# A change to a kernel

A Trainium2 kernel in Tile for eight cores. Each change is traced through the code before it is run; then its result is given, and at the end why.

## The reference

~~~python
import numpy as np
import jax
import jax.numpy as jnp
def _softmax(x, axis=-1):
    return jax.nn.softmax(x, axis=axis)
def _gelu(x):
    return jax.nn.gelu(x, approximate=True)
def _silu(x):
    return jax.nn.silu(x)
def _sigmoid(x):
    return jax.nn.sigmoid(x)
def _layernorm(x, axis=-1, eps=1e-05):
    m = jnp.mean(x, axis=axis, keepdims=True)
    v = jnp.var(x, axis=axis, keepdims=True)
    return (x - m) / jnp.sqrt(v + eps)
def _scatter_add(tgt, idx, src, axis=0):
    return tgt.at[idx].add(src)
def _segment_sum(src, seg, n):
    return jax.ops.segment_sum(src, seg, n)
kernel_name = 'mk_sandwich_d1_jaxref_r4_343e3b'
def setup_float32(seed: int=0):
    np.random.seed(seed)
    _w = jnp.asarray
    def _L0_attn_setup():
        import jax, jax.numpy as jnp
        import numpy as np
        H = 16
        G = 4
        THETA = 10000.0
        def _rope(x, cos, sin):
            x0 = x[..., ::2]
            x1 = x[..., 1::2]
            r0 = x0 * cos - x1 * sin
            r1 = x0 * sin + x1 * cos
            return jnp.stack([r0, r1], axis=-1).reshape(x.shape)
        key = jax.random.key(0)
        ks = jax.random.split(key, 5)
        B, S, D = (2, 512, 256)
        return {'x': jax.random.normal(ks[0], (B, S, D), jnp.float32), 'Wq': jax.random.normal(ks[1], (D, D), jnp.float32) * 0.02, 'Wk': jax.random.normal(ks[2], (D, D // G), jnp.float32) * 0.02, 'Wv': jax.random.normal(ks[3], (D, D // G), jnp.float32) * 0.02, 'Wo': jax.random.normal(ks[4], (D, D), jnp.float32) * 0.02}
    _L0_attn_in = _L0_attn_setup()
    def _L0_ffn_setup():
        import jax, jax.numpy as jnp
        import numpy as np
        THRESH_FACTOR = 0.7
        def ternary_quantize(w):
            delta = THRESH_FACTOR * jnp.mean(jnp.abs(w))
            return jnp.where(w > delta, 1.0, jnp.where(w < -delta, -1.0, 0.0)).astype(w.dtype)
        key = jax.random.key(0)
        k1, k2, k3 = jax.random.split(key, 3)
        B, S, D_IN, D_OUT = (8, 1024, 256, 256)
        inp = {'input': jax.random.normal(k1, (B, S, D_IN), dtype=jnp.float32), 'weight': jax.random.normal(k2, (D_OUT, D_IN), dtype=jnp.float32) * (1.0 / np.sqrt(D_IN)), 'alpha': jnp.ones((1,), dtype=jnp.float32), 'bias': jax.random.normal(k3, (D_OUT,), dtype=jnp.float32) * (1.0 / np.sqrt(D_IN))}
        return inp
    _L0_ffn_in = _L0_ffn_setup()
    _d = {'L0_attn_x': _L0_attn_in['x'], 'L0_attn_Wq': _L0_attn_in['Wq'], 'L0_attn_Wk': _L0_attn_in['Wk'], 'L0_attn_Wv': _L0_attn_in['Wv'], 'L0_attn_Wo': _L0_attn_in['Wo'], 'L0_ffn_weight': _L0_ffn_in['weight'], 'L0_ffn_alpha': _L0_ffn_in['alpha'], 'L0_ffn_bias': _L0_ffn_in['bias']}
    _x0 = _d['L0_attn_x']
    _d['L0_attn_x'] = jax.random.normal(jax.random.fold_in(jax.random.key(0), 1), (8, 1024, 256), dtype=_x0.dtype)
    del _x0
    return _d
def reference_float32(L0_attn_x, L0_attn_Wq, L0_attn_Wk, L0_attn_Wv, L0_attn_Wo, L0_ffn_weight, L0_ffn_alpha, L0_ffn_bias):
    def _L0_attn_ref(x, Wq, Wk, Wv, Wo):
        import jax, jax.numpy as jnp
        import numpy as np
        H = 16
        G = 4
        THETA = 10000.0
        def _rope(x, cos, sin):
            x0 = x[..., ::2]
            x1 = x[..., 1::2]
            r0 = x0 * cos - x1 * sin
            r1 = x0 * sin + x1 * cos
            return jnp.stack([r0, r1], axis=-1).reshape(x.shape)
        B, S, D = x.shape
        hd = D // H
        Hkv = H // G
        q = x @ Wq
        k = x @ Wk
        v = x @ Wv
        k = jnp.repeat(k.reshape(B, S, Hkv, hd), G, axis=2)
        v = jnp.repeat(v.reshape(B, S, Hkv, hd), G, axis=2)
        inv = 1.0 / THETA ** (jnp.arange(0, D, 2, dtype=jnp.float32) / D)
        ang = jnp.arange(S, dtype=jnp.float32)[:, None] * inv[None, :]
        q = _rope(q, jnp.cos(ang)[None], jnp.sin(ang)[None])
        angk = ang[:, :hd // 2]
        k = _rope(k, jnp.cos(angk)[None, :, None, :], jnp.sin(angk)[None, :, None, :])
        q = q.reshape(B, S, H, hd).transpose(0, 2, 1, 3)
        k = k.transpose(0, 2, 1, 3)
        v = v.transpose(0, 2, 1, 3)
        scores = jnp.einsum('bhqd,bhkd->bhqk', q, k) / jnp.sqrt(jnp.float32(D))
        p = jax.nn.softmax(scores, axis=-1)
        o = jnp.einsum('bhqk,bhkd->bhqd', p, v)
        o = o.transpose(0, 2, 1, 3).reshape(B, S, D)
        return o @ Wo
    def _L0_ffn_ref(input, weight, alpha, bias):
        import jax, jax.numpy as jnp
        import numpy as np
        THRESH_FACTOR = 0.7
        def ternary_quantize(w):
            delta = THRESH_FACTOR * jnp.mean(jnp.abs(w))
            return jnp.where(w > delta, 1.0, jnp.where(w < -delta, -1.0, 0.0)).astype(w.dtype)
        w_ternary = ternary_quantize(weight)
        w_eff = w_ternary * alpha
        out = jnp.einsum('bsd,od->bso', input, w_eff) + bias
        return out
    x = L0_attn_x
    x = x + _layernorm(_L0_attn_ref(_layernorm(x, axis=-1), L0_attn_Wq, L0_attn_Wk, L0_attn_Wv, L0_attn_Wo), axis=-1)
    x = x + _layernorm(_L0_ffn_ref(_layernorm(x, axis=-1), L0_ffn_weight, L0_ffn_alpha, L0_ffn_bias), axis=-1)
    return x
_drawn_inputs = setup_float32
def setup_float32(seed=0):
    import zlib
    import numpy as np
    out = dict(_drawn_inputs(seed))
    spreads = {}
    factors = {'L0_attn_Wq': 3.738, 'L0_attn_Wk': 3.697, 'L0_ffn_bias': 8.0}
    for name, (base, spread) in spreads.items():
        noise = np.random.default_rng([zlib.crc32(name.encode()), seed]).standard_normal(out[name].shape)
        drawn = base * np.exp(spread * noise) if base else spread * noise
        out[name] = jnp.asarray(drawn.astype(out[name].dtype))
    for name, factor in factors.items():
        out[name] = (out[name] * factor).astype(out[name].dtype)
    return out
def setup_inputs():
    return {k: jnp.asarray(v).astype(jnp.bfloat16) for k, v in setup_float32(0).items()}
def reference(**inputs):
    out = reference_float32(**{k: v.astype(jnp.float32) for k, v in inputs.items()})
    return jax.tree.map(lambda v: v.astype(jnp.bfloat16), out)
~~~

## The kernel

This version passes the check below.

~~~python
import numpy as np
import ml_dtypes
from concourse import mybir
from concourse.libnrt import PhysicalAddress
from concourse.replica_groups import get_dma_mask_from_physical, logical_to_physical_core_id
B, S, D = 8, 1024, 256
H, G, HKV, HD = 16, 4, 4, 16
NT = 8
CHUNKS = [(0, 2), (2, 4), (4, 6), (6, 7), (7, 8)]
LAG = 1
NARM = 512
BOUND = 60.0
AF = mybir.ActivationFunctionType
ALU = mybir.AluOpType
AX = mybir.AxisListType
def input_shard_spec():
    return {"L0_attn_x": (("core_a", "core_b", "hbm"), None, None)}
def _tables():
    inv = (1.0 / np.power(np.float32(10000.0), np.arange(0, D, 2, dtype=np.float32) / np.float32(D))).astype(np.float32)
    tok = np.arange(S).reshape(128, NT).T.reshape(-1)
    ang = (tok.astype(np.float32)[:, None] * inv[None, :]).astype(np.float32).astype(np.float64)
    cos, sin = np.cos(ang), np.sin(ang)
    sign = np.where(np.arange(HD) % 2 == 0, -1.0, 1.0)
    q = np.zeros((128, HKV, S))
    for g in range(HKV):
        for hh in range(G):
            f = (g * G + hh) * (HD // 2) + np.arange(HD) // 2
            q[hh * 32:hh * 32 + 16, g] = cos[:, f].T
            q[hh * 32 + 16:hh * 32 + 32, g] = (sin[:, f] * sign[None, :]).T
    k = np.zeros((128, S))
    f = np.arange(HD) // 2
    for g in range(HKV):
        k[g * 16:g * 16 + 16] = cos[:, f].T
        k[64 + g * 16:64 + g * 16 + 16] = (sin[:, f] * sign[None, :]).T
    rep = np.zeros((128, HKV, 128))
    for g in range(HKV):
        for c in range(128):
            rep[g * 16 + c % 16, g, c] = 1.0
            rep[64 + g * 16 + c % 16, g, c] = 1.0
    bf = ml_dtypes.bfloat16
    return q.astype(bf), k.astype(bf), rep.astype(bf), np.eye(128).astype(bf)
def kernel(tc, ins, outs):
    nc = tc.nc
    bf, f32 = mybir.dt.bfloat16, mybir.dt.float32
    qtab_np, ktab_np, rep_np, id_np = _tables()
    qtab_d = nc.inline_tensor(qtab_np, name="qtab")
    ktab_d = nc.inline_tensor(ktab_np, name="ktab")
    rep_d = nc.inline_tensor(rep_np, name="rep")
    id_d = nc.inline_tensor(id_np, name="ident")
    x_d = ins["L0_attn_x"]
    out_d = outs[0]
    groups = [list(range(8))]
    ET = mybir.EngineType
    PE, DVE, ACT, POOL = ET.PE, ET.DVE, ET.Activation, ET.Pool
    import contextlib
    with contextlib.ExitStack() as es:
        cst = es.enter_context(tc.sbuf_pool(name="cst", bufs=1))
        wb = es.enter_context(tc.sbuf_pool(name="wb", bufs=2))
        wk = es.enter_context(tc.sbuf_pool(name="wk", bufs=4))
        pp = es.enter_context(tc.sbuf_pool(name="pp", bufs=12))
        sp = es.enter_context(tc.psum_pool(name="sp", bufs=2))
        avp = es.enter_context(tc.psum_pool(name="avp", bufs=1))
        mp = es.enter_context(tc.psum_pool(name="mp", bufs=1))
        x_sb = cst.tile([128, NT, D], bf, name="x_sb")
        xv = x_d[0].rearrange("(p t) d -> p t d", p=128)
        ident = cst.tile([128, 128], bf, name="ident")
        wk_raw = cst.tile([128, 2, 64], bf, name="wk_raw")
        wq_raw = cst.tile([128, 2, D], bf, name="wq_raw")
        ktab = cst.tile([128, S], bf, name="ktab_sb")
        rep = cst.tile([128, HKV, 128], bf, name="rep_sb")
        qtab = cst.tile([128, HKV, S], bf, name="qtab_sb")
        wv = cst.tile([128, 2, 64], bf, name="wv")
        wo = cst.tile([128, 2, D], bf, name="wo")
        fw = cst.tile([128, 2, D], bf, name="fw")
        bias = cst.tile([128, D], bf, name="bias")
        alpha = cst.tile([128, 1], bf, name="alpha")
        warm = cst.tile([128, 1], f32, name="warm")
        eps = cst.tile([128, 1], f32, name="eps")
        nc.vector.memset(eps[:], 1e-5)
        def wview(k):
            return ins[k][:, :].rearrange("(j p) n -> p j n", p=128)
        c0 = CHUNKS[0][1] * 128
        nc.scalar.dma_start(out=wk_raw[:], in_=wview("L0_attn_Wk"))
        nc.scalar.dma_start(out=wq_raw[:], in_=wview("L0_attn_Wq"))
        nc.scalar.activation(warm[:], eps[:], AF.Sqrt)
        nc.gpsimd.dma_start(out=ident[:], in_=id_d[:])
        nc.sync.dma_start(out=x_sb[:, 0:2], in_=xv[:, 0:2])
        nc.sync.dma_start(out=x_sb[:, 2:4], in_=xv[:, 2:4])
        nc.sync.dma_start(out=ktab[:], in_=ktab_d[:])
        nc.sync.dma_start(out=rep[:], in_=rep_d[:])
        nc.sync.dma_start(out=qtab[:, 0, 0:c0], in_=qtab_d[:, 0, 0:c0])
        nc.sync.dma_start(out=x_sb[:, 4:6], in_=xv[:, 4:6])
        nc.sync.dma_start(out=x_sb[:, 6:8], in_=xv[:, 6:8])
        nc.sync.dma_start(out=wv[:], in_=wview("L0_attn_Wv"))
        nc.sync.dma_start(out=qtab[:, 1:, 0:c0], in_=qtab_d[:, 1:, 0:c0])
        nc.sync.dma_start(out=qtab[:, :, c0:], in_=qtab_d[:, :, c0:])
        nc.sync.dma_start(out=wo[:], in_=wview("L0_attn_Wo"))
        nc.sync.dma_start(out=fw[:], in_=wview("L0_ffn_weight"))
        nc.sync.dma_start(out=bias[:], in_=ins["L0_ffn_bias"][None, :].to_broadcast([128, D]))
        nc.sync.dma_start(out=alpha[:], in_=ins["L0_ffn_alpha"][None, :].to_broadcast([128, 1]))
        nhalf = cst.tile([128, 8], f32, name="nhalf")
        nc.vector.memset(nhalf[:], -0.5)
        vext = cst.tile([128, NT, HKV, 17], bf, name="vext")
        nc.vector.memset(vext[:, :, :, 16:17], 1.0)
        onesm = cst.tile([128, 128], f32, name="onesm")
        nc.vector.memset(onesm[:], 0.7 / (D * D))
        wkk = cst.tile([128, 2, 2, 64], bf, name="wkk")
        wqq = [cst.tile([128, 2, G, 2, HD], bf, name=f"wqq{g}") for g in range(HKV)]
        def stack_k():
            nc.gpsimd.tensor_copy(wkk[:, :, 0], wk_raw[:])
            for e in range(2):
                nc.gpsimd.tensor_copy(wkk[:, :, 1].rearrange("p j (c e) -> p j c e", e=2)[:, :, :, e],
                                      wk_raw[:].rearrange("p j (c e) -> p j c e", e=2)[:, :, :, 1 - e])
        def stack_q(g):
            for j in range(2):
                wq_v = wq_raw[:, j, g * 64:(g + 1) * 64].rearrange("p (h c) -> p h c", c=HD)
                nc.gpsimd.tensor_copy(wqq[g][:, j, :, 0], wq_v)
                for e in range(2):
                    nc.gpsimd.tensor_copy(wqq[g][:, j, :, 1].rearrange("p h (c e) -> p h c e", e=2)[:, :, :, e],
                                          wq_v.rearrange("p h (c e) -> p h c e", e=2)[:, :, :, 1 - e])
        xnT = cst.tile([128, 2, S], bf, name="xnT")
        krep = cst.tile([128, HKV, S], bf, name="krep")
        qrot = cst.tile([128, HKV, S], bf, name="qrot")
        def bank(big, dt, shape):
            n = int(np.prod(shape))
            per = 512 if dt == f32 else 1024
            if big == 2:
                t = avp.tile([128, per], dt, name="av")
            elif big:
                t = sp.tile([128, 3 * per], dt, name="s_ps")
            else:
                t = mp.tile([128, per], dt, name="m_ps")
            v = t[:, 0:n]
            if len(shape) == 2:
                v = v.rearrange("p (a b) -> p a b", a=shape[0])
            if len(shape) == 3:
                v = v.rearrange("p (a b c) -> p a b c", a=shape[0], b=shape[1])
            return v
        def rstd_act(mv, n, nm):
            sd = wk.tile([128, n], f32, name=f"sd{nm}")
            nc.scalar.activation(sd[:], mv[:, :, 1], AF.Sqrt, bias=eps[:, 0:1])
            r = wk.tile([128, n], f32, name=f"r{nm}")
            nc.vector.reciprocal(r[:], sd[:])
            return r
        def rstd_pool(mv, n, nm):
            ve = wk.tile([128, n], f32, name=f"ve{nm}")
            nc.gpsimd.tensor_scalar(ve[:], mv[:, :, 1], 1e-5, 1.0, ALU.add, ALU.mult)
            r = wk.tile([128, n], f32, name=f"rp{nm}")
            nc.gpsimd.tensor_tensor(r[:], ve[:], nhalf[:, 0:n], ALU.pow)
            return r
        def stats(srcs, nm):
            n = len(srcs)
            st = wk.tile([128, n, 6], f32, name=f"st_{nm}")
            mv = wk.tile([128, n, 2], f32, name=f"mv_{nm}")
            for i, s in enumerate(srcs):
                nc.vector.bn_stats(st[:, i], s)
            for i, s in enumerate(srcs):
                nc.vector.bn_aggr(mv[:, i], st[:, i])
            return mv
        def q_proj(g, t0, t1, big=False):
            n = (t1 - t0) * 128
            cs = slice(t0 * 128, t1 * 128)
            q_ps = bank(big, f32, [n])
            for j in range(2):
                nc.tensor.matmul(q_ps, lhsT=wqq[g][:, j].rearrange("p h a c -> p (h a c)"),
                                 rhs=xnT[:, j, cs], start=j == 0, stop=j == 1)
            nc.vector.tensor_tensor(qrot[:, g, cs], q_ps, qtab[:, g, cs], ALU.mult)
        kp = cst.tile([128, S], bf, name="kp")
        def k_rep(g, t0, t1, act, big):
            cs = slice(t0 * 128, t1 * 128)
            kr_ps = bank(big, f32, [(t1 - t0) * 128])
            nc.tensor.matmul(kr_ps, lhsT=rep[:, g], rhs=kp[:, cs], start=True, stop=True)
            if act:
                nc.scalar.copy(krep[:, g, cs], kr_ps)
            else:
                nc.vector.tensor_copy(krep[:, g, cs], kr_ps)
        def v_proj(t0, n):
            v_ps = bank(0, f32, [n, 64])
            for i in range(n):
                t = t0 + i
                for j in range(2):
                    nc.tensor.matmul(v_ps[:, i], lhsT=xnT[:, j, t * 128:(t + 1) * 128], rhs=wv[:, j], start=j == 0, stop=j == 1)
            nc.vector.tensor_copy(vext[:, t0:t0 + n, :, 0:16], v_ps.rearrange("p t (g c) -> p t g c", g=HKV))
        xc = cst.tile([128, NT, D], f32, name="xc")
        mvs = {}
        fr = {}
        mv_of, r_of = {}, {}
        FB = {0: 1, 2: 2, 4: 0, 6: 2}
        def f_st(t0, tiles=(0, 1)):
            if 0 in tiles:
                fr[t0] = wk.tile([128, 2, 6], f32, name=f"st_x{t0}")
            for i in tiles:
                nc.vector.bn_stats(fr[t0][:, i], x_sb[:, t0 + i])
        def f_ag(t0):
            mv = cst.tile([128, 2, 2], f32, name=f"mv_x{t0}")
            for i in range(2):
                nc.vector.bn_aggr(mv[:, i], fr[t0][:, i])
                mvs[t0 + i] = mv[:, i, 0:1]
            fr[t0] = rstd_pool(mv, 2, f"x{t0}")
            for i in range(2):
                mv_of[t0 + i], r_of[t0 + i] = mv[:, i, 1:2], fr[t0][:, i:i + 1]
        def f_xn(t0):
            fr[t0] = [fr[t0]]
            for i in range(2):
                t = t0 + i
                xn = wk.tile([128, D], bf, name="xn")
                nc.vector.tensor_scalar(xn[:], x_sb[:, t], mvs[t], fr[t0][0][:, i:i + 1], ALU.subtract, ALU.mult)
                fr[t0].append(xn)
        def f_first():
            mv = cst.tile([128, 2, 2], f32, name="mv_x0")
            sds = []
            fr[0] = [None]
            for t in range(2):
                st = wk.tile([128, 6], f32, name=f"st_x0{t}")
                nc.vector.bn_stats(st[:], x_sb[:, t])
                nc.vector.bn_aggr(mv[:, t], st[:])
                mvs[t] = mv[:, t, 0:1]
                sd = wk.tile([128, 1], f32, name=f"sdx0{t}")
                nc.scalar.activation(sd[:], mv[:, t, 1:2], AF.Sqrt, bias=eps[:, 0:1])
                sds.append(sd)
            nc.scalar.activation(warm[:], sds[1][:], AF.Exp)
            for t in range(2):
                r = wk.tile([128, 1], f32, name=f"rx0{t}")
                nc.vector.reciprocal(r[:], sds[t][:])
                xn = wk.tile([128, D], bf, name="xn")
                nc.vector.tensor_scalar(xn[:], x_sb[:, t], mvs[t], r[:, 0:1], ALU.subtract, ALU.mult)
                fr[0].append(xn)
        def f_tr(t0):
            xT_ps = bank(FB[t0], bf, [2, 256])
            for i in range(2):
                for j in range(2):
                    nc.tensor.transpose(xT_ps[:, j, i * 128:(i + 1) * 128], fr[t0][1 + i][:, j * 128:(j + 1) * 128], ident[:])
            fr[t0] = xT_ps
        def f_copy(t0):
            nc.vector.tensor_copy(xnT[:, :, t0 * 128:(t0 + 2) * 128], fr[t0])
        def f_kmm(t0):
            cs = slice(t0 * 128, (t0 + 2) * 128)
            k_ps = bank(2 if t0 == 0 else FB[t0], f32, [256])
            for j in range(2):
                nc.tensor.matmul(k_ps, lhsT=wkk[:, j].rearrange("p a c -> p (a c)"), rhs=xnT[:, j, cs], start=j == 0, stop=j == 1)
            fr[t0] = k_ps
        def f_kmul(t0):
            cs = slice(t0 * 128, (t0 + 2) * 128)
            nc.vector.tensor_tensor(kp[:, cs], fr[t0], ktab[:, cs], ALU.mult)
        def k_rep2(t0, where, g0=0):
            cs = slice(t0 * 128, (t0 + 2) * 128)
            kr_ps = bank(where, f32, [2, 256])
            for g in range(2):
                nc.tensor.matmul(kr_ps[:, g], lhsT=rep[:, g0 + g], rhs=kp[:, cs], start=True, stop=True)
            for g in range(2):
                nc.vector.tensor_copy(krep[:, g0 + g, cs], kr_ps[:, g])
        woc = cst.tile([128, 2, D], bf, name="woc")
        wT = cst.tile([128, 2, D], bf, name="wT")
        bc = cst.tile([128, D], f32, name="bc")
        def centre(dst, src, nm):
            n = src.shape[1]
            sm = wk.tile([128, n], f32, name=f"sm{nm}")
            nc.vector.tensor_reduce(sm[:], src, axis=AX.X, op=ALU.add)
            nc.vector.tensor_scalar(sm[:], sm[:], 1.0 / D, None, ALU.mult)
            for j in range(n):
                nc.vector.tensor_scalar(dst[:, j], src[:, j], sm[:, j:j + 1], None, ALU.subtract)
        tern = []
        def ternary0():
            rs = wk.tile([128, 1], f32, name="rs")
            nc.vector.tensor_reduce(rs[:], fw[:].rearrange("p a b -> p (a b)"), axis=AX.X, op=ALU.add, apply_absolute_value=True)
            tern.append(rs)
        def ternary():
            rs = tern.pop()
            d_ps = bank(False, f32, [1])
            nc.tensor.matmul(d_ps, lhsT=onesm[:], rhs=rs[:], start=True, stop=True)
            dl = wk.tile([128, 2], f32, name="dl")
            nc.vector.tensor_copy(dl[:, 0:1], d_ps)
            nc.vector.tensor_scalar(dl[:, 1:2], d_ps, -1.0, None, ALU.mult)
            al = wk.tile([128, 1], f32, name="al")
            nc.vector.tensor_copy(al[:], alpha[:])
            ta = wb.tile([128, 2, D], bf, name="ta")
            tb = wb.tile([128, 2, D], bf, name="tb")
            nc.vector.tensor_scalar(ta[:], fw[:], dl[:, 0:1], al[:, 0:1], ALU.is_gt, ALU.mult)
            nc.vector.tensor_scalar(tb[:], fw[:], dl[:, 1:2], al[:, 0:1], ALU.is_lt, ALU.mult)
            nc.vector.tensor_tensor(ta[:], ta[:], tb[:], ALU.subtract)
            tern.append(ta)
        def ternary2():
            ta = tern[0]
            w_ps = bank(False, bf, [2, D])
            for jo in range(2):
                for ji in range(2):
                    nc.tensor.transpose(w_ps[:, ji, jo * 128:(jo + 1) * 128], ta[:, jo, ji * 128:(ji + 1) * 128], ident[:])
            wt = wb.tile([128, 2, D], bf, name="wt")
            nc.vector.tensor_copy(wt[:], w_ps)
            centre(wT, wt[:], "t")
        res = cst.tile([128, NT, D], bf, name="res")
        on = cst.tile([128, NT, D], bf, name="on")
        hsum = cst.tile([128, G], bf, name="hsum")
        nc.vector.memset(hsum[:], 0.0)
        for h in range(G):
            nc.vector.memset(hsum[32 * h:32 * h + 32, h:h + 1], 1.0)
        gm = cst.tile([128, 2, HKV], f32, name="gm")
        nc.vector.memset(gm[:], 0.0)
        flag = cst.tile([1, 1], f32, name="flag")
        flags = cst.tile([1, 8, 1], f32, name="flags")
        flag_i = cst.tile([1, 1], mybir.dt.int32, name="flag_i")
        sqq = cst.tile([128, HKV, S], bf, name="sqq")
        sqk = cst.tile([128, S], bf, name="sqk")
        def squares(dst, src):
            for g in range(HKV):
                for i in range(4):
                    cs = slice(i * 256, (i + 1) * 256)
                    nc.gpsimd.tensor_tensor(dst(g, cs), src(g, cs), src(g, cs), ALU.mult)
        def norms(sq, dst):
            n_ps = bank(0, f32, [NT * G])
            for t in range(NT):
                nc.tensor.matmul(n_ps[:, t * G:(t + 1) * G], lhsT=sq[:, t * 128:(t + 1) * 128], rhs=hsum[:], start=True, stop=True)
            nc.vector.tensor_reduce(dst, n_ps, axis=AX.X, op=ALU.max)
        def norms_q(g):
            norms(sqq[:, g], gm[:, 0, g:g + 1])
        def norms_k():
            norms(sqk[:], gm[:, 1, 0:1])
        def decide():
            mx2 = wk.tile([128, 2], f32, name="mx2")
            nc.vector.tensor_reduce(mx2[:], gm[:], axis=AX.X, op=ALU.max)
            mxb = wk.tile([128, 2], bf, name="mxb")
            nc.vector.tensor_scalar(mxb[:], mx2[:], 3.0e38, None, ALU.min)
            dec.append(mxb)
        dec = []
        def decide2():
            mxb = dec.pop()
            m_ps = bank(0, f32, [2, 128])
            for i in range(2):
                nc.tensor.matmul(m_ps[0:1, i], lhsT=mxb[:, i:i + 1], rhs=ident[:], start=True, stop=True)
            m2 = wk.tile([1, 2], f32, name="m2")
            nc.vector.tensor_reduce(m2[:], m_ps[0:1], axis=AX.X, op=ALU.max)
            pr = wk.tile([1, 1], f32, name="pr")
            nc.vector.tensor_tensor(pr[:], m2[:, 0:1], m2[:, 1:2], ALU.mult)
            nc.vector.tensor_scalar(pr[:], pr[:], (BOUND * 16.0) ** 2, None, ALU.is_le)
            nc.vector.tensor_scalar(flag[:], pr[:], -1.0, 1.0, ALU.mult, ALU.add)
            with tc.collective(replica_groups=groups, shared_outs=[flags[:]], sems=1) as cc:
                (recv,) = cc.sems
                inc = cc.remote_dma_broadcast_einops(flags[:], flag[:], remote_sem=recv, repeat="R p f -> S p R f")
                cc.wait_inc(recv, inc, acquire=[flags[:]])
        def decide3():
            nc.vector.tensor_reduce(flag_i[:], flags[:].rearrange("p r f -> p (r f)"), axis=AX.X, op=ALU.max)
        items = []
        group_of = {}
        for ci, (t0, t1) in enumerate(CHUNKS):
            kpb = 4 // (t1 - t0)
            gps = [(0, 1), (2, 3)] if ci == 0 else [(g,) for g in range(HKV)]
            for gp in gps:
                for k0 in range(0, NT, kpb):
                    for g in gp:
                        for h in range(G):
                            items.append((ci, g, h, list(range(k0, k0 + kpb))))
                for g in gp:
                    group_of[ci, g] = gp
        batches = [items[0:3], items[3:6], items[6:8]] + [items[i:i + 3] for i in range(8, len(items), 3)]
        live = {}
        def scores(b):
            its = batches[b]
            s_ps = sp.tile([128, 3, 512], f32, name="s_ps")
            for k in range(4):
                for i, (ci, g, h, ks) in enumerate(its):
                    t0, t1 = CHUNKS[ci]
                    n = (t1 - t0) * 128
                    if k < len(ks):
                        nc.tensor.matmul(s_ps[:, i, k * n:(k + 1) * n], lhsT=krep[32 * h:32 * h + 32, g, ks[k] * 128:(ks[k] + 1) * 128],
                                         rhs=qrot[32 * h:32 * h + 32, g, t0 * 128:t1 * 128], start=True, stop=True)
            live[b] = s_ps
        def expo(b):
            p_sb = pp.tile([128, 3, 512], bf, name="p_sb")
            m = len(batches[b])
            nc.scalar.activation(p_sb[:, 0:m], live[b][:, 0:m], AF.Exp, scale=1.0 / 16.0)
            live[b] = p_sb
        avs = {}
        now = [0]
        closed = [0]
        def opens(b, i):
            ci, g, h, ks = batches[b][i]
            return h == 0 and ks[0] == 0 and g == group_of[ci, g][0]
        def av(b, i):
            ci, g, h, ks = batches[b][i]
            gp = group_of[ci, g]
            t0, t1 = CHUNKS[ci]
            nq = t1 - t0
            nh = G * len(gp)
            hh = (g - gp[0]) * G + h
            n = nq * 128
            if opens(b, i):
                avs[ci, gp] = avp.tile([128, 512], f32, name="av")
            avv = avs[ci, gp][:, 0:nq * nh * 17].rearrange("p (t h c) -> p t h c", t=nq, h=nh)
            for k, kt in enumerate(ks):
                for q in range(nq):
                    first = kt == 0 and hh == 0 and q == 0
                    last = kt == NT - 1 and hh == nh - 1 and q == nq - 1
                    nc.tensor.matmul(avv[:, q, hh], lhsT=live[b][:, i, k * n + q * 128:k * n + (q + 1) * 128], rhs=vext[:, kt, g],
                                     start=first, stop=last, skip_group_check=True)
            if last:
                with tc.high_priority(offset=2000):
                    rc = wk.tile([128, nq, nh, 1], f32, name=f"rc{nq}")
                    nc.vector.reciprocal(rc[:], avv[:, :, :, 16:17])
                    nc.vector.tensor_tensor(on[:, t0:t1, gp[0] * 64:(gp[-1] + 1) * 64].rearrange("p t (h c) -> p t h c", h=nh),
                                            avv[:, :, :, 0:16], rc[:].to_broadcast([128, nq, nh, 16]), ALU.mult)
                closed[0] = now[0]
                if gp[-1] == HKV - 1:
                    chunk_done(ci)
        light, free, long = set(), {decide3}, set()
        slow = [0]
        light.add(decide3)
        def post(t, n, big, part=None):
            rstd = rstd_act if big else rstd_pool
            st = {}
            ts = range(n)
            def s1():
                onT = wb.tile([128, n, 2, 128], bf, name=f"onT{n}")
                o_ps = bank(big, bf, [n, 2, 128])
                for i in ts:
                    for j in range(2):
                        nc.tensor.transpose(o_ps[:, i, j], on[:, t + i, j * 128:(j + 1) * 128], ident[:])
                nc.vector.tensor_copy(onT[:], o_ps)
                st["onT"] = onT
            def s2(i):
                if i == 0:
                    st["y"] = bank(big, f32, [n, D])
                y_ps = st["y"]
                for j in range(2):
                    nc.tensor.matmul(y_ps[:, i], lhsT=st["onT"][:, i, j], rhs=woc[:, j], start=j == 0, stop=j == 1)
                if i < n - 1:
                    return
                mv = stats([y_ps[:, i] for i in ts], f"y{n}")
                st["r"] = rstd(mv, n, f"y{n}")
            def s2b():
                y_ps, r = st["y"], st["r"]
                st["xb"] = wb.tile([128, n, D], bf, name=f"xb{n}")
                st["x1"] = wb.tile([128, n, D], f32, name=f"x1{n}")
                if n == 1:
                    nc.vector.scalar_tensor_tensor(st["xb"][:, 0], y_ps[:, 0], r[:, 0:1], xc[:, t], ALU.mult, ALU.add)
                    nc.vector.scalar_tensor_tensor(st["x1"][:, 0], y_ps[:, 0], r[:, 0:1], x_sb[:, t], ALU.mult, ALU.add)
                    return
                xf = wb.tile([128, n, D], f32, name=f"xf{n}")
                for i in ts:
                    nc.vector.scalar_tensor_tensor(xf[:, i], y_ps[:, i], r[:, i:i + 1], xc[:, t + i], ALU.mult, ALU.add)
                    nc.gpsimd.tensor_copy(st["xb"][:, i], xf[:, i])
                for i in ts:
                    nc.gpsimd.tensor_scalar(st["x1"][:, i], xf[:, i], mvs[t + i], 1.0, ALU.add, ALU.mult)
            def s3():
                t_ps = bank(big, bf, [n, 2, 128])
                for i in ts:
                    for j in range(2):
                        nc.tensor.transpose(t_ps[:, i, j], st["xb"][:, i, j * 128:(j + 1) * 128], ident[:])
                xT = wb.tile([128, n, 2, 128], bf, name=f"xT{n}")
                nc.vector.tensor_copy(xT[:], t_ps)
                st["xT"] = xT
                mv = stats([st["xb"][:, i] for i in ts], f"w{n}")
                st["r2"] = rstd(mv, n, f"w{n}")
            def s4(i):
                if i == 0:
                    st["z"] = bank(big, f32, [n, D])
                z_ps = st["z"]
                for j in range(2):
                    nc.tensor.matmul(z_ps[:, i], lhsT=st["xT"][:, i, j], rhs=wT[:, j], start=j == 0, stop=j == 1)
                if i < n - 1:
                    return
            def s4b():
                z_ps = st["z"]
                z = wb.tile([128, n, D], f32, name=f"z{n}")
                st["zs"] = z
                for i in ts:
                    nc.vector.scalar_tensor_tensor(z[:, i], z_ps[:, i], st["r2"][:, i:i + 1], bc[:], ALU.mult, ALU.add)
                mv = stats([z[:, i] for i in ts], f"z{n}")
                st["rz"] = rstd(mv, n, f"z{n}")
            def s4c():
                z, r = st["zs"], st["rz"]
                for i in ts:
                    nc.vector.scalar_tensor_tensor(res[:, t + i], z[:, i], r[:, i:i + 1], st["x1"][:, i], ALU.mult, ALU.add)
            light.update((s2b, s4b, s4c))
            if n == 2:
                long.update((s2b, s4b))
            return [s1] + [lambda i=i: s2(i) for i in ts] + [s2b, s3] + [lambda i=i: s4(i) for i in ts] + [s4b, s4c]
        lst = {}
        w2 = cst.tile([128, 2, D], bf, name="w2")
        xw = cst.tile([128, D], f32, name="xw")
        ve7 = cst.tile([128, 1], f32, name="ve7")
        sd7 = cst.tile([128, 1], f32, name="sd7")
        wocT = cst.tile([128, 2, D], bf, name="wocT")
        def product_t():
            w_ps = bank(0, bf, [2, D])
            for j in range(2):
                for e in range(2):
                    nc.tensor.transpose(w_ps[:, e, j * 128:(j + 1) * 128], woc[:, j, e * 128:(e + 1) * 128], ident[:])
            nc.vector.tensor_copy(wocT[:], w_ps)
        def product(j):
            p_ps = bank(0, f32, [D])
            for e in range(2):
                nc.tensor.matmul(p_ps, lhsT=wocT[:, e, j * 128:(j + 1) * 128], rhs=wT[:, e], start=e == 0, stop=e == 1)
            nc.vector.tensor_copy(w2[:, j], p_ps)
        def last_x():
            t = NT - 1
            nc.gpsimd.tensor_scalar(ve7[:], mv_of[t], 1e-5, 1.0, ALU.add, ALU.mult)
            nc.gpsimd.tensor_tensor(sd7[:], ve7[:], r_of[t], ALU.mult)
            p_ps = bank(0, f32, [D])
            for j in range(2):
                nc.tensor.matmul(p_ps, lhsT=xnT[:, j, t * 128:(t + 1) * 128], rhs=wT[:, j], start=j == 0, stop=j == 1)
            nc.vector.tensor_scalar(xw[:], p_ps, sd7[:, 0:1], None, ALU.mult)
        def last_early(t):
            o_ps = bank(0, bf, [128])
            nc.tensor.transpose(o_ps, on[:, t, 0:128], ident[:])
            lst["T"] = wb.tile([128, 2, 128], bf, name="onTl")
            nc.vector.tensor_copy(lst["T"][:, 0], o_ps)
        def rstd_sq(src, nm):
            junk = wb.tile([128, D], bf, name="junk")
            ss = wk.tile([128, 1], f32, name=f"ss{nm}")
            nc.scalar.activation(junk[:], src, AF.Square, scale=D ** -0.5, accum_out=ss[:])
            sd = wk.tile([128, 1], f32, name=f"sl{nm}")
            nc.scalar.activation(sd[:], ss[:], AF.Sqrt, bias=eps[:, 0:1])
            r = wk.tile([128, 1], f32, name=f"rl{nm}")
            nc.vector.reciprocal(r[:], sd[:])
            return ss, r
        def last_y0():
            lst["y"] = [bank(1, f32, [D]), bank(0, f32, [D]), bank(1, f32, [D])]
            last_mm(0, 0)
            last_mm(1, 0)
        def last_mm(i, j):
            nc.tensor.matmul(lst["y"][i], lhsT=lst["T"][:, j], rhs=(woc, woc, w2)[i][:, j], start=j == 0, stop=j == 1)
        def last(t):
            o_ps = bank(2, bf, [128])
            nc.tensor.transpose(o_ps, on[:, t, 128:256], ident[:])
            nc.vector.tensor_copy(lst["T"][:, 1], o_ps)
            y, yv, yw = lst["y"]
            last_mm(2, 0)
            for i in range(3):
                last_mm(i, 1)
            jd = wb.tile([128, D], bf, name="jd")
            s2 = wk.tile([128, 1], f32, name="s2")
            nc.vector.scalar_tensor_tensor(jd[:], yv, 2.0 / D, xc[:, t], ALU.mult, ALU.mult, accum_out=s2[:])
            ss, r = rstd_sq(y, "y")
            a = wk.tile([128, 1], f32, name="a")
            nc.vector.tensor_scalar(a[:], ss[:], r[:, 0:1], s2[:, 0:1], ALU.mult, ALU.add)
            sd = wk.tile([128, 1], f32, name="sdw")
            nc.scalar.activation(sd[:], a[:], AF.Sqrt, scale=r[:, 0:1], bias=ve7[:, 0:1])
            u = wb.tile([128, D], f32, name="ul")
            nc.vector.scalar_tensor_tensor(u[:], yw, r[:, 0:1], xw[:], ALU.mult, ALU.add)
            r2 = wk.tile([128, 1], f32, name="rlw")
            nc.vector.reciprocal(r2[:], sd[:])
            z = wb.tile([128, D], f32, name="zl")
            nc.vector.scalar_tensor_tensor(z[:], u[:], r2[:, 0:1], bc[:], ALU.mult, ALU.add)
            x1 = wb.tile([128, D], f32, name="x1l")
            nc.vector.scalar_tensor_tensor(x1[:], yv, r[:, 0:1], x_sb[:, t], ALU.mult, ALU.add)
            _, rz = rstd_sq(z[:], "z")
            nc.vector.scalar_tensor_tensor(res[:, t], z[:], rz[:, 0:1], x1[:], ALU.mult, ALU.add)
        evs = {}
        def gather(t0, t1):
            n = (t1 - t0) * D
            if t0 not in evs:
                evs[t0] = cst.tile([128, 8, n], bf, name=f"ev{t0}")
                nc.gpsimd.memset(evs[t0][:], 0.0)
            if now[0] == 0:
                return
            ev = evs[t0]
            src = res[:, t0:t1].rearrange("p t d -> p (t d)")
            with tc.collective(replica_groups=groups, shared_outs=[ev[:]], sems=1) as cc:
                (recv,) = cc.sems
                for arm in tc.SwitchCoreId([POOL], n=NARM):
                    r = arm.logical % 8
                    cores = [logical_to_physical_core_id(arm.logical - r + i, arm.pa.node_id) for i in range(8)]
                    masks = [get_dma_mask_from_physical(c, cores[0]) for c in cores]
                    cc.remote_dma(ev[:, r], src, remote_sem=recv, pid=PhysicalAddress.from_phys(cores[0]).pnc,
                                  routing_id=arm.pa.rid, dma_engine_mask=masks[r])
                    if r == 0:
                        cc.wait_inc(recv, sum(bin(m).count("1") for m in masks), acquire=[ev[:]])
            ov = out_d.rearrange("r (p t) d -> p r t d", p=128)
            nc.sync.dma_start(out=ov[:, :, t0:t1], in_=ev[:].rearrange("p r (t d) -> p r t d", d=D))
        def send(t0, t1):
            n = (t1 - t0) * D
            if t0 not in evs:
                evs[t0] = cst.tile([128, 8, n], bf, name=f"ev{t0}")
            ev = evs[t0]
            src = res[:, t0:t1].rearrange("p t d -> p (t d)")
            with tc.collective(replica_groups=groups, shared_outs=[ev[:]], sems=1) as cc:
                (recv,) = cc.sems
                inc = cc.remote_dma_broadcast_einops(ev[:], src, remote_sem=recv, repeat="R p f -> S p R f")
                cc.wait_inc(recv, inc, acquire=[ev[:]])
            ov = out_d.rearrange("r (p t) d -> p r t d", p=128)
            nc.sync.dma_start(out=ov[:, :, t0:t1], in_=ev[:].rearrange("p r (t d) -> p r t d", d=D))
        nb = len(batches)
        start_of = {}
        for b, its in enumerate(batches):
            for ci, g, h, ks in its:
                start_of.setdefault((ci, g), b)
        bg = {}
        def at(b, fn):
            bg.setdefault(min(max(b, 0), nb - 1), []).append(fn)
        def q_piece(g, t0):
            return lambda: q_proj(g, t0, t0 + 2)
        def k_piece(t0):
            return lambda: k_rep2(t0, 0, 2)
        pieces = [q_piece(2, 0), k_piece(0), q_piece(3, 0), k_piece(2), lambda: v_proj(4, 4), k_piece(4), q_piece(0, 2), k_piece(6), q_piece(1, 2),
                  ternary0, q_piece(2, 2), ternary, q_piece(3, 2), ternary2]
        pieces += [q_piece(g, t0) for t0 in (4, 6) for g in range(HKV)]
        pieces += [norms_k, last_x, product_t, lambda: product(0), lambda: product(1)]
        pieces += [lambda g=g: norms_q(g) for g in range(HKV)] + [decide, decide2]
        at(15, lambda: centre(woc, wo[:], "o"))
        at(19, lambda: centre(bc[:, None], bias[:, None], "b"))
        due = {}
        free_at = [0]
        def chunk_done(ci):
            t0, t1 = CHUNKS[ci]
            n = t1 - t0
            if ci == len(CHUNKS) - 1:
                return
            plan = zip(*(((1, 2, 3, 4, 7, 8, 9, 10, 12), (1, 2, 3, 2, 1, 2, 3, 2, 0)) if n == 2 else ((1, 2, 3, 4, 5, 6, 8), (1, 2, 2, 1, 2, 2, 0))))
            base = max(now[0], free_at[0] - 1)
            for (off, hold), s in zip(plan, post(t0, n, False)):
                due.setdefault(base + off, []).append((s, hold))
                last_b = base + off
            fin = lambda: send(t0, t1)
            light.add(fin)
            free.add(fin)
            due.setdefault(last_b + 1, []).append((fin, 0))
        tl = CHUNKS[-1][0]
        with tc.manual_schedule(engines={PE, DVE}):
            with tc.manual_schedule(engines={ACT, POOL}):
                stack_k()
                stack_q(0)
                f_first()
                f_tr(0)
                f_st(2, (0,))
                f_copy(0)
                f_st(2, (1,))
                stack_q(1)
                f_ag(2)
                f_kmm(0)
                f_kmul(0)
                q_proj(0, 0, 2)
                k_rep(0, 0, 2, True, True)
                f_xn(2)
                q_proj(1, 0, 2, 2)
                k_rep(1, 0, 2, False, False)
                scores(0)
                expo(0)
                f_tr(2)
                f_st(4)
                scores(1)
                expo(1)
                f_copy(2)
                f_ag(4)
                f_st(6, (0,))
                f_kmm(2)
                scores(2)
                expo(2)
                f_kmul(2)
                f_xn(4)
                k_rep2(2, 2)
                f_tr(4)
                scores(3)
                expo(3)
                f_copy(4)
                f_st(6, (1,))
                f_ag(6)
                f_kmm(4)
                scores(4)
                expo(4)
                f_kmul(4)
                k_rep2(4, 0)
                scores(5)
                expo(5)
                f_xn(6)
                f_tr(6)
                scores(6)
                expo(6)
                f_copy(6)
                f_kmm(6)
                f_kmul(6)
                scores(7)
                expo(7)
                k_rep2(6, 2)
                v_proj(0, 4)
                for g in range(2, HKV):
                    stack_q(g)
            tc.no_sync_barrier()
            for t in range(NT):
                nc.gpsimd.tensor_scalar(xc[:, t], x_sb[:, t], mvs[t], 1.0, ALU.subtract, ALU.mult)
            queue = []
            done_av = 0
            for b in range(7, nb):
                now[0] = b
                if b < nb - 1:
                    scores(b + 1)
                if b > 7:
                    expo(b)
                if b == nb - 1:
                    nc.scalar.activation(warm[:], live[b][:, 0, 0:1], AF.Sqrt)
                while done_av <= b - LAG:
                    queue += [(done_av, i) for i in range(len(batches[done_av]))]
                    done_av += 1
                todo = sorted(due.pop(b, []), key=lambda e: e[0] in light)
                heavy = any(fn not in light for fn, _ in todo)
                take = all(fn in free for fn, _ in todo) and b >= free_at[0] and pieces and (b < 12 or b >= 20 or b % 4 < 3)
                npop = 0
                if b == nb - 2:
                    last_early(tl)
                while queue and b > 7:
                    qb, qi = queue[0]
                    wide = 1
                    if (opens(qb, qi) and ((qb > b - LAG - wide and 0 < qb < nb - 4) or closed[0] == b)) or npop >= (3 if take or heavy else 5):
                        break
                    queue.pop(0)
                    npop += 1
                    av(qb, qi)
                for fn, hold in todo:
                    fn()
                    if fn in long:
                        slow[0] = b
                    free_at[0] = max(free_at[0], b + hold)
                if take:
                    pieces.pop(0)()
                    if not pieces:
                        due.setdefault(b + 8, []).append((decide3, 0))
                    if len(pieces) == 11:
                        squares(lambda g, cs: sqq[:, g, cs], lambda g, cs: qrot[:, g, cs])
                if b == 20:
                    now[0] = 0
                    gather(tl, tl + 1)
                    now[0] = b
                if b == 15:
                    squares(lambda g, cs: sqk[32 * g:32 * g + 32, cs], lambda g, cs: krep[32 * g:32 * g + 32, g, cs])
                for fn in bg.get(b, []):
                    fn()
            assert not pieces
            for k in sorted(due):
                for fn, _ in due[k]:
                    fn()
            queue += [(nb - 1, i) for i in range(len(batches[nb - 1]))]
            for qb, qi in queue:
                av(qb, qi)
            last_y0()
            last(tl)
        gather(tl, tl + 1)
        rv = nc.values_load(flag_i[0:1, 0:1], min_val=0, max_val=1, skip_runtime_bounds_check_because="a comparison wrote it, 0 or 1")
        with tc.If(rv != 0):
            for t in range(NT):
                for g in range(HKV):
                    av_ps = avp.tile([128, 512], f32, name="av")
                    avv = av_ps[:, 0:G * 17].rearrange("p (h c) -> p h c", h=G)
                    for h in range(G):
                        hs = slice(32 * h, 32 * h + 32)
                        s_ps = sp.tile([128, 3, 512], f32, name="s_ps")
                        for i in range(2):
                            nc.tensor.matmul(s_ps[:, i], lhsT=qrot[hs, g, t * 128:(t + 1) * 128], rhs=krep[hs, g, i * 512:(i + 1) * 512],
                                             start=True, stop=True)
                        mx = wk.tile([128, 1], f32, name="mx")
                        nc.vector.tensor_reduce(mx[:], s_ps[:, 0:2], axis=AX.XY, op=ALU.max)
                        nmx = wk.tile([128, 1], f32, name="nmx")
                        nc.vector.tensor_scalar(nmx[:], mx[:], -1.0 / 16.0, None, ALU.mult)
                        p_sb = pp.tile([128, 3, 512], bf, name="p_sb")
                        nc.scalar.activation(p_sb[:, 0:2], s_ps[:, 0:2], AF.Exp, scale=1.0 / 16.0, bias=nmx[:, 0:1])
                        t_ps = bank(0, bf, [NT, 128])
                        pf = p_sb[:].rearrange("p a b -> p (a b)")
                        for kt in range(NT):
                            nc.tensor.transpose(t_ps[:, kt], pf[:, kt * 128:(kt + 1) * 128], ident[:])
                        pT = pp.tile([128, 3, 512], bf, name="p_sb")
                        pTf = pT[:].rearrange("p a b -> p (a b)")
                        nc.vector.tensor_copy(pTf[:, 0:NT * 128].rearrange("p (k q) -> p k q", k=NT), t_ps)
                        for kt in range(NT):
                            nc.tensor.matmul(avv[:, h], lhsT=pTf[:, kt * 128:(kt + 1) * 128], rhs=vext[:, kt, g],
                                             start=h == 0 and kt == 0, stop=h == G - 1 and kt == NT - 1, skip_group_check=True)
                    rc = wk.tile([128, 1, G, 1], f32, name="rc1")
                    nc.vector.reciprocal(rc[:, 0], avv[:, :, 16:17])
                    nc.vector.tensor_tensor(on[:, t, g * 64:(g + 1) * 64].rearrange("p (h c) -> p h c", h=G),
                                            avv[:, :, 0:16], rc[:, 0].to_broadcast([128, G, 16]), ALU.mult)
            for t in range(0, NT, 2):
                for fn in post(t, 2, False):
                    fn()
            for t0, t1 in CHUNKS:
                send(t0, t1)
~~~

## The check

Each version is built for the chip and then run in the instruction-level simulator with its race detector on. The run must end, and the outputs must be finite and agree with the reference within bounds. A version can fail by a data race, a semaphore race, a deadlock, NaN or inf, wrong values, a read of memory that it has not written, or a refusal by the build. The simulator fills memory that was never written with NaN and refuses most reads of bytes that still belong to an earlier tile. Tile gives a tile its slot at its first write; tiles of one tag take their slots in the order in which the code first writes them, while other ready work may be reordered; a deadlock over slots is found when the kernel is built.

## Change 1, to the kernel above

~~~diff
--- before.py
+++ after.py
@@ -472,7 +472,7 @@
                     nc.vector.scalar_tensor_tensor(res[:, t + i], z[:, i], r[:, i:i + 1], st["x1"][:, i], ALU.mult, ALU.add)
             light.update((s2b, s4b, s4c))
             if n == 2:
-                long.update((s2b, s4b))
+                long.add(s2b)
             return [s1] + [lambda i=i: s2(i) for i in ts] + [s2b, s3] + [lambda i=i: s4(i) for i in ts] + [s4b, s4c]
         lst = {}
         w2 = cst.tile([128, 2, D], bf, name="w2")
@@ -699,7 +699,7 @@
                 while queue and b > 7:
                     qb, qi = queue[0]
                     wide = 1
-                    if (opens(qb, qi) and ((qb > b - LAG - wide and 0 < qb < nb - 4) or closed[0] == b)) or npop >= (3 if take or heavy else 5):
+                    if (opens(qb, qi) and ((qb > b - LAG - wide and 0 < qb < nb - 4) or closed[0] == b or (closed[0] == b - 1 and slow[0] == b - 2))) or npop >= (3 if take or heavy else 5):
                         break
                     queue.pop(0)
                     npop += 1
~~~

### Trace

1. Hunk 1, in `post`: `long.update((s2b, s4b))` becomes `long.add(s2b)`, so `slow[0] = b` is set only by an n == 2 `s2b`. Hunk 2, in the break test before `av`: adds `(closed[0] == b - 1 and slow[0] == b - 2)`, which delays a group opening. No shape, pool or operand changes. The trace order moves for tags `av`, `p_sb` and `m_ps`, among others, and for the tiles `on` and `res`.

2. Numbers needed. Chunks give 64, 64, 64, 32, 32 items, 256 in all. Batches are 3+3+2 items, then 83 more, so `nb` = 86, with item i≥8 in batch 3+(i-8)//3. Groups start at 0, 32, 64, 80, 96, 112, 128, 144, 160, 176, 192, 200, 208, 216, 224, 232, 240, 248. Pops per trip are 3 with `take` or `heavy`, else 5.

3. First trips. b=8..14 pop 3 each (head 21), b=15 pops 5 (26), and b=17 reaches 32 and closes. b=18 reaches 35, b=19 pops 5 (40), and b=27 reaches 64. `chunk_done(0)` therefore uses base 27: s1 at 28, s2 at 29 and 30, s2b at 31, s3 at 34, s4 at 35 and 36, s4b at 37, s4c at 39, send at 40. `slow` is still 0, so nothing differs so far.

4. Does the new clause ever fire? b=28..30 reach 73, b=31 reaches 78 and sets `slow` = 31, b=32 pops 78 and 79 and sets `closed` = 32. At b=33, `closed` = b-1 and `slow` = b-2, so item 80 is held and nothing is popped. The old version pops to 83 there. It does fire.

5. Could the backlog exhaust the 12 `p_sb` slots? New heads: b=34..36 give 83, 86, 89; 37 gives 94; 38 closes at 96; 39 gives 101; 40..42 give 104, 107, 110; 43 closes at 112; 44..48 give 115 to 127; 49 closes at 128. Batch b's exponent at b=49 stands beside unread batches from about 42 on, well under 12. No slot cycle there.

6. Middle trips. Base 49 puts s2b at 53 (head 142, `slow` = 53). b=54 closes at 144; b=55 is held by the clause. 56..58 give 147, 150, 153; 59 gives 158; 60 closes at 160; 61 gives 165; 62 and 63 give 168 and 171, emptying `pieces`, so `decide3` lands at 71 and the assertion on `pieces` holds. 64 closes at 176, 65..67 give 181, 186, 191, and 68 closes at 192.

7. Base 68: 69 and 70 give 195 and 198; 71 closes at 200; 72 runs s2b (205, `slow` = 72); 73 closes at 208; 74 is held again. 75 and 76 give 211 and 214; 77 closes at 216; 78 gives 221; 79 closes at 224, calling `chunk_done(3)` with base 79. Its s1..s4b fall at 80..85.

8. Last trips. b=80 has s1, so 227; b=81 has s2, so 230; b=82 is light but 230 and 231 close the group, and item 232 is stopped by `closed[0] == b`: head 232. b=83 has s3, heavy: 235.

9. Who still needs items at fixed trips? `if b == nb - 2: last_early(tl)` runs at b=84, before the pop loop. It transposes `on[:, t, 0:128]` with t=7, the heads of g=0 and g=1. Columns 64:128 are written only when item 239 (g=1 of the last chunk, items 232..239) is popped with `last`. The head is 235: b=84 reaches 238 (s4 is heavy) and b=85 pops 239. The read precedes the write in the trace.

10. Does the old order meet that deadline by the same count? Without the clause, chunk closes come at 47, 65 and 75; then 77 gives 227, 78 gives 230, 79 closes at 232, 80 and 81 give 235 and 238, and 82 closes at 240. So item 239 precedes b=84, consistent with the passing kernel.

11. Could another write cover those bytes? `on` comes from `cst` under its own name; no memset touches it, and the fallback's write under `tc.If` comes later. Token tile 7 is written only by chunk (7, 8). Dependencies follow trace order, so the transpose gets no wait on the later normalisation; the latter is instead ordered after the read. The bytes hold NaN fill.

12. Remaining: `p_sb` at b=84 spans batches 78 to 84, seven slots. Leftover s4c and send at 87 and 88 run in the `sorted(due)` loop. Both close. Forecast: the certain first fault is the transpose reading never-written `on[:, 7, 64:128]`; NaN downstream is its consequence.

Verdict before the run: it reads memory that it has not written, or goes out of bounds (chance of passing: 4 in 100).

### Result

The version produced NaN or inf.

~~~text
concourse.bass_interp.WorkerFailure: Worker process crashed during simulation: 3 (exit code 1), 5 (exit code 1), 6 (exit code 1), 7 (exit code 1), 8 (exit code 1)
Worker 3 raised bass_rust.NonfiniteError: m_ps_2765 has 8192 nan elements, 50%
(The other workers' errors are in this exception's `raised`, and on stderr.)
~~~

## Trying a fix

Steps 9 and 11 found it: 8192 NaN in `m_ps_2765` is 64 by 128, half of `o_ps`, from unwritten `on[:, 7, 64:128]`. Hunk 2's hold at b=74 sets it off. Item 239 must precede b=84; bounding the hold avoids moving `last_early` among live `m_ps` tiles.

~~~diff
--- before.py
+++ after.py
@@ -700,5 +700,5 @@
                     qb, qi = queue[0]
                     wide = 1
-                    if (opens(qb, qi) and ((qb > b - LAG - wide and 0 < qb < nb - 4) or closed[0] == b or (closed[0] == b - 1 and slow[0] == b - 2))) or npop >= (3 if take or heavy else 5):
+                    if (opens(qb, qi) and ((qb > b - LAG - wide and 0 < qb < nb - 4) or closed[0] == b or (b < nb - 12 and closed[0] == b - 1 and slow[0] == b - 2))) or npop >= (3 if take or heavy else 5):
                         break
                     queue.pop(0)
~~~

The holds at 33 and 55 stay. Without the one at 74, heads run 213, 216, 219, 222, 224, 229, 232, 235, and 240 at b=82, two trips before `last_early`. `chunk_done(3)` still has base 79, from `free_at`, so its `s4c` and send run after the loop as in the failing version. The `p_sb` lag stays below 12 and `pieces` empties at 63. The remaining risk is a second fault in that late tail, hidden by the NaN. Chance of passing: 89 in 100.

The patched version passed the check.

The run confirms that the read of `on` is now fed in time; the patched version was not run on a chip. The patch cures the fault at its source. It gives up one of the change's three holds, b=74, and keeps those at b=33 and b=55. The feared second fault in the late tail did not show. `last_early` still depends on counted trips; an assertion there that item 239 has been popped would expose another slip.

## Why change 1 failed

The rule comes from the code: a read traced at a fixed trip needs its producer popped earlier, because no dependency leads from a later write back to it. What protected `last_early` before the change was only the pop count: item 239 went at b=82.

On a chip this does harm: the transpose would take stale bytes, and `last_mm` would carry them into token tile 7 (not run).

The trace in hindsight. The trace ranked the unwritten read itself first, and the run reported its NaN. Steps 8 and 9 decided it, and both hold: recounting gives their heads, as it gives step 10's b=82 without the clause. Step 11 holds on the missing writer: half of the transpose's output was NaN, which fits columns 64:128 having no earlier writer. The patched version passed with only the hold at b=74 gone. No step rested on left-out lines.

To carry over. When a change delays a work queue in an unrolled schedule, recount the queue head at every read pinned to a fixed trip, such as `b == nb - 2`. The dependency tracking cannot order a read after a write that is traced later.
